# A change to a kernel

A Trainium2 kernel in raw Bass. Each change is traced through the code before it is run; then its result is given, and at the end why.

## The inputs

From the reference program:

~~~python
kernel_name = 'mk_seq_preln_d1_jaxref_r2_c3e78d'
~~~

The reference program's inputs, by name, type and shape:

~~~text
L0_attn_x: float32 [2, 8192, 512]
L0_attn_Wq: float32 [512, 512]
L0_attn_bq: float32 [512]
L0_attn_Wk: float32 [512, 512]
L0_attn_bk: float32 [512]
L0_attn_Wv: float32 [512, 512]
L0_attn_bv: float32 [512]
L0_attn_Wg1: float32 [512, 16]
L0_attn_bg1: float32 [16]
L0_attn_Wg2: float32 [16, 512]
L0_attn_bg2: float32 [512]
L0_ffn_router_w: float32 [64, 512]
L0_ffn_w_gate: float32 [64, 512, 384]
L0_ffn_w_up: float32 [64, 512, 384]
L0_ffn_w_down: float32 [64, 384, 512]
L0_ffn_ws_gate_up: float32 [512, 768]
L0_ffn_ws_down: float32 [384, 512]
~~~

## The kernel

This version passes the check below. Parts that the changes do not touch are left out, as marked.

~~~python
import math
from contextlib import ExitStack
import concourse.bass as bass
from concourse import mybir
ACT = mybir.ActivationFunctionType
ALU = mybir.AluOpType
AX = mybir.AxisListType
f32, f32r, bf16, i32 = mybir.dt.float32, mybir.dt.float32r, mybir.dt.bfloat16, mybir.dt.int32
P = 128
DIM = 512
KC = DIM // P
H, D = 16, 32
C = 64
# ... lines 14 to 18 left out
NTOK = BATCH * LEN
TB = 256
NT = TB // P
# ... lines 22 to 24 left out
NBLK = NTOK // TB
E, TOPK, CAP = 64, 8, 256
# ... lines 27 to 29 left out
ST = CAP // P
ROW = DIM + E
EPS = 1e-5
SCALE = 1.0 / math.sqrt(D)
NEG = -3.0e38
NOWHERE = 32768
GB = 4
WPART = KC * F
WCOLS = 3 * WPART
AHEAD = 4
EARLY = (slice(0, AHEAD + 1), slice(AHEAD + 1, E))
PIECES = ([slice(i * WPART // 2, (i + 1) * WPART // 2) for i in range(4)]
          + [slice(2 * WPART + i * DIM, 2 * WPART + (i + 1) * DIM) for i in range(FC)])
JOBS = {
# ... lines 44 to 47 left out
def jobs_back(job):
    bank, ahead = JOBS[job]
    mine = [j for j in ORDER if JOBS[j][0] == bank]
    at = mine.index(job)
    for back in range(1, 3 * len(mine)):
        turns, i = divmod(at - back, len(mine))
        yield mine[i], JOBS[mine[i]][1] + turns - ahead
class Event:
    def __init__(self, sem, n, early):
        self.sem, self.n, self.early = sem, n, early
    def after(self, block, k):
        return self.early + self.n * block + k + 1
class Turn:
    def __init__(self, pair, odd):
        self.pair, self.odd = pair, odd
    def value(self, event, k=None, back=0):
        k = event.n - 1 if k is None else k
        return self.pair * (2 * event.n) + event.after(self.odd - back, k)
    def next(self, n=1):
        return Turn(self.pair, self.odd + n)
    @property
    def exists(self):
        return not isinstance(self.pair, int) or 0 <= self.pair * 2 + self.odd < NBLK
    @property
    def buf(self):
        return self.odd % 2
def layer_kernel(nc, x, Wq, bq, Wk, bk, Wv, bv, Wg1, bg1, Wg2, bg2, router_w, w_gate, w_up, w_down,
                 ws_gate_up, ws_down, out):
    x_rows = x.rearrange("b l d -> (b l) d").rearrange("(n t p) d -> n p t d", t=NT, p=P)
    out_flat = out.rearrange("b l d -> (b l) d")
    out_rows = out_flat.rearrange("(n t p) d -> n p t d", t=NT, p=P)
    norm_dram = nc.dram_tensor("norm_rows", (NTOK, ROW), f32, kind="Internal").ap()
# ... lines 80 to 100 stand in the diff
        upto = sb("upto", [P, TB], bf16)
        neg_half = sb("neg_half", [P, NT])
        keep = sb("keep", [P, NBLK + 1])
        wq, wk, wv = ([sb(f"{n}{i}", [P, KC, DIM], f32r) for i in "hl"] for n in ("wq", "wk", "wv"))
        wsgu = [sb(f"wsgu{i}", [P, KC, 2 * F], f32r) for i in "hl"]
        wsd = [sb(f"wsd{i}", [P, FC, DIM], f32r) for i in "hl"]
        wg1 = [sb(f"wg1{i}", [P, KC, GP], f32r) for i in "hl"]
        wg2 = sb("wg2", [GP, DIM], f32r)
# ... lines 109 to 118 left out
        X = [sb(f"X{i}", [P, NT, DIM]) for i in range(2)]
# ... lines 120 to 124 left out
        XN = sb("XN", [P, NT, DIM])
# ... lines 126 to 131 left out
        AL = sb("AL", [P, KC, NS * PAD])
# ... lines 133 to 144 left out
        U = sb("U", [P, KC, D])
        R = sb("R", [P, NCH, KC, D])
        MX = [sb(f"MX{i}", [P, 8]) for i in range(2)]
        PR = [sb(f"PR{i}", [P, 8, C]) for i in range(2)]
# ... lines 149 to 153 left out
        X2 = sb("X2", [P, NT, DIM])
# ... lines 155 to 158 left out
        XR = sb("XR", [P, NT, ROW])
        LT = sb("LT", [2 * E, TB])
        LG = sb("LG", [P, NT, E])
        rmx = sb("rmx", [P, NT])
        PB = sb("PB", [P, NT, E])
        rsu = sb("rsu", [P, NT])
        rre = sb("rre", [P, NT])
        top = sb("top", [P, NT, 8])
        RP = sb("RP", [P, NT, E])
# ... lines 168 to 174 stand in the diff
        bank = [ctx.enter_context(nc.psum_tensor(f"bank{i}", [P, 512], f32)) for i in range(GB)]
        sa = ctx.enter_context(nc.psum_tensor("sa", [P, 2, 512], f32))
        pt_bank = ctx.enter_context(nc.psum_tensor("pt_bank", [P, 512], f32))
        ot_bank = ctx.enter_context(nc.psum_tensor("ot_bank", [P, 512], f32))
        begun = sem("begun")
        consts_made = sem("consts_made")
# ... lines 181 to 187 stand in the diff
        w_low = sem("w_low")
        pool_chain = sem("pool_chain")
        pe_apart, dve_apart, pool_apart = (sem(f"{e}_apart") for e in ("pe", "dve", "pool"))
        primed = []
        def event(name, n=1, ahead=1):
# ... lines 193 to 201 stand in the diff
        xn_ready = event("xn_ready")
        xt_filled = event("xt_filled", 2)
        xh_ready = event("xh_ready", 2)
        xl_ready = event("xl_ready", 2)
        g1_filled = event("g1_filled")
        g1_tanh = event("g1_tanh", 2)
        s1_made = event("s1_made")
# ... lines 209 to 254 left out
        rows_ready = event("rows_ready")
        pos_filled = event("pos_filled")
        pos_used = event("pos_used")
        counts_ready = event("counts_ready")
        gu_filled = event("gu_filled", 3)
        gu_tanh = event("gu_tanh", 3)
        gu_ready = event("gu_ready", 3)
        hh_ready = event("hh_ready", 3)
        hl_ready = event("hl_ready", 3)
        dn_filled = event("dn_filled", 2)
        out_ready = event("out_ready", 2)
        dve_chain = sem("dve_chain")
        READ = {"DK": (dk_used, 0), "G1": (g1_tanh, 1),
# ... lines 268 to 276 left out
        def bank_of(job):
            return bank[JOBS[job][0]]
        def pieces_of(w, chunks, width):
            return [w[:, 0:chunks, i:i + TB] for i in range(0, width, TB)]
        stages = [QT[0], QT[1], KT[0], KT[1], QD, KD, V, X2, KTok, AL, XN]
        staged = []
        for w, src, chunks, width in ((wq, Wq, KC, DIM), (wk, Wk, KC, DIM), (wv, Wv, KC, DIM),
                                      (wsgu, ws_gate_up, KC, 2 * F), (wsd, ws_down, FC, DIM)):
            rows = src.rearrange("(c p) n -> p c n", p=P)
            for i, (high, low) in enumerate(zip(pieces_of(w[0], chunks, width), pieces_of(w[1], chunks, width))):
                st = stages[len(staged)]
                st = (st[:, :, :].rearrange("p a b -> p (a b)")[:, 0:chunks * TB].rearrange("p (c n) -> p c n", c=chunks))
                staged.append((st, high, low, rows[:, :, i * TB:(i + 1) * TB]))
        wg2_f = OTs[0][:, :, :].rearrange("p a b -> p (a b)")
        wg1_f = XR[:, 1, 0:KC * GP].rearrange("p (c n) -> p c n", c=KC)
        rw = XR[0:E, 0, 0:DIM]
        staged.append((wg1_f, wg1[0][:, :, :], wg1[1][:, :, :], None))
        WEIGHT_DMAS = 5 + 3 * len(COPIES)
        piece_in = [sem(f"piece_in{i}") for i in range(len(staged) - 1)]
        block = ctx.enter_context(nc.Block())
        @block.sync
        def _(sp):
            def load_x(t):
                sp.dma_start(X[t.buf][:, :, :], x_rows[t.pair * 2 + t.odd, :, :, :]).then_inc(x_loaded.sem, 16)
            sp.wait_ge(begun, 1)
            load_x(Turn(0, 0))
            for (dst, _, _, src), come in zip(staged[:-1], piece_in):
                sp.dma_start(dst, src).then_inc(come, 16)
            sp.wait_ge(gate_clear, 1)
            for at in COPIES:
                sp.dma_start(wg1_f[:, :, at:at + GH], Wg1.rearrange("(c p) n -> p c n", p=P)).then_inc(weights_in, 16)
                sp.dma_start(wg2_f[at:at + GH, :], Wg2).then_inc(weights_in, 16)
                sp.dma_start(b1[at:at + GH, :], bg1.rearrange("(p o) -> p o", o=1)).then_inc(weights_in, 16)
            sp.dma_start(rw, router_w).then_inc(weights_in, 16)
            for dst, src in ((bq4, bq), (bk4, bk), (b2, bg2)):
                sp.dma_start(dst[:, :], src.rearrange("(c p) -> p c", p=P)).then_inc(weights_in, 16)
            sp.dma_start(bvb[:, :], bv.rearrange("(o n) -> o n", o=1).to_broadcast([P, DIM])).then_inc(weights_in, 16)
            load_x(Turn(0, 1))
            block_counts = counts_dram.rearrange("(e n) t -> n e t", n=NBLK)
            def turn(t, last):
                sp.wait_ge(x2_ready.sem, t.value(x2_ready))
                if not last:
                    load_x(Turn(t.pair, t.odd + 2))
                sp.wait_ge(rows_ready.sem, t.value(rows_ready))
                sp.dma_start(norm_rows[t.pair * 2 + t.odd, :, :, :], XR[:, :, :]).then_inc(rows_stored.sem, 16)
                sp.wait_ge(out_ready.sem, t.value(out_ready))
                sp.dma_start(out_rows[t.pair * 2 + t.odd, :, :, :], X2[:, :, :]).then_inc(out_stored.sem, 16)
                sp.wait_ge(counts_ready.sem, t.value(counts_ready))
                sp.dma_start(block_counts[t.pair * 2 + t.odd, :, :], CT[t.buf][:, :]).then_inc(counts_stored.sem, 16)
            with sp.Fori(0, NBLK // 2 - 1) as pair:
# ... lines 327 to 341 stand in the diff
            def link(ins):
                links[0] += 1
                ins.then_inc(pool_chain, 1)
                pool.wait_ge(pool_chain, links[0])
            for ev in primed:
                pool.sem_inc(ev.sem, ev.early)
            pool.sem_inc(begun, 1)
# ... lines 349 to 351 left out
            link(nc.gpsimd.memset(ident[:, :], 0.0))
            link(nc.gpsimd.affine_select(out=ident[:, :], in_=ident[:, :], compare_op=ALU.not_equal, fill=1.0,
                                         base=0, pattern=[[-1, P]], channel_multiplier=1))
            link(nc.gpsimd.memset(fold_ident[:, :], 0.0))
            for h in range(2):
                link(nc.gpsimd.affine_select(out=fold_ident[h * E:(h + 1) * E, :], in_=fold_ident[h * E:(h + 1) * E, :],
                                             compare_op=ALU.not_equal, fill=1.0, base=0, pattern=[[-1, E]],
                                             channel_multiplier=1))
            link(nc.gpsimd.memset(causal[:, :], 0.0))
            for h in range(2):
                link(nc.gpsimd.affine_select(out=causal[h * C:(h + 1) * C, :], in_=causal[h * C:(h + 1) * C, :],
                                             compare_op=ALU.is_ge, fill=NEG, base=0, pattern=[[-1, C]],
                                             channel_multiplier=1))
            link(nc.gpsimd.memset(decay_mask[:, :], math.sqrt(D)))
            for h in range(2):
                link(nc.gpsimd.affine_select(out=decay_mask[h * C:(h + 1) * C, :],
                                             in_=decay_mask[h * C:(h + 1) * C, :], compare_op=ALU.is_gt,
                                             fill=0.0, base=0, pattern=[[0, 2], [1, C]], channel_multiplier=-1))
            link(nc.gpsimd.memset(upto[:, :], 1.0))
            link(nc.gpsimd.affine_select(out=upto[:, 0:P], in_=upto[:, 0:P], compare_op=ALU.is_ge, fill=0.0,
                                         base=0, pattern=[[1, P]], channel_multiplier=-1))
# ... lines 373 to 375 left out
            link(nc.gpsimd.memset(keep[:, 0:NBLK:NBLK // BATCH], 0.0))
# ... lines 377 to 385 left out
            def bc(ap, n):
                return ap.unsqueeze(2).to_broadcast([ap.shape[0], ap.shape[1], n])
# ... lines 388 to 392 left out
            def unpair(t):
# ... lines 394 to 397 left out
                nc.gpsimd.tensor_tensor(inverse[:, :, 0:half], PV[:, :, :], running[:, :, HC:half:-1],
                                        ALU.mult).then_inc(folded.sem, 1)
                nc.gpsimd.tensor_tensor(inverse[:, :, half:HC], PV[:, :, ::-1], running[:, :, half:0:-1],
                                        ALU.mult).then_inc(folded.sem, 1)
            def fold(t):
                pool.wait_ge(qd_ready.sem, t.value(qd_ready, back=1))
                nc.gpsimd.tensor_tensor(r_mid[:, :].unsqueeze(2), halves(PV[:, :, 0:1]), halves(running[:, :, 1:2]),
                                        ALU.mult).then_inc(folded.sem, 1)
# ... lines 406 to 408 left out
                nc.gpsimd.tensor_tensor(first, first, bc(m, HC), ALU.mult).then_inc(folded.sem, 1)
                pool.wait_ge(folded.sem, t.value(folded, 2))
                first = halves(running[:, :, 0:HC])
                nc.gpsimd.tensor_tensor(first, first, bc(r_mid[:, :], HC), ALU.mult).then_inc(folded.sem, 1)
            def split(ap):
                return ap.rearrange("p c (s t) -> p (c s) t", t=HC)
            def decayed_q(t):
# ... lines 416 to 419 left out
                nc.gpsimd.tensor_tensor(split(QD[:, :, :]), split(QT[t.buf][:, :, :]), running[:, :, 0:HC],
                                        ALU.mult).then_inc(qd_ready.sem, 1)
            def decayed_k(t):
# ... lines 423 to 425 left out
                nc.gpsimd.tensor_tensor(KD[:, :, :], KT[t.buf][:, :, :], RI[:, :, :], ALU.mult).then_inc(kd_ready.sem, 1)
# ... lines 427 to 448 left out
        def _(act):
            def normalise(t):
                act.wait_ge(shift1_ready.sem, t.value(shift1_ready))
                act.wait_ge(xt_filled.sem, t.value(xt_filled, back=1))
                for k in range(NT):
                    ins = nc.scalar.activation(XN[:, k, :], X[t.buf][:, k, :], ACT.Identity, bias=sh1[:, k:k + 1],
                                               scale=rs1[:, k:k + 1])
                ins.then_inc(xn_ready.sem, 1)
            def xt_evac(t, k):
# ... lines 458 to 461 left out
                nc.scalar.activation(XT[0][:, 2 * k:2 * k + 2, :], XT_BANK[k].rearrange("p (a b) -> p a b", a=2),
                                     ACT.Copy).then_inc(xh_ready.sem, 1)
# ... lines 464 to 495 left out
            def exp(t, u):
                b = u % 2
                act.wait_ge(max_ready.sem, t.value(max_ready, u))
                for j in range(8):
                    ins = nc.scalar.activation(PR[b][:, j, :], PR[b][:, j, :], ACT.Exp, bias=MX[b][:, j:j + 1], scale=1.0,
                                               accum_out=SU[b][:, j:j + 1])
                ins.then_inc(exped.sem, 1)
# ... lines 503 to 509 left out
            def x2t(t, k):
                act.wait_ge(gu_filled.sem, t.value(gu_filled, back=1))
# ... lines 512 to 514 left out
            def hidden_high(t, m):
                act.wait_ge(gu_ready.sem, t.value(gu_ready, m))
                if m == 0:
                    act.wait_ge(dn_filled.sem, t.value(dn_filled, back=1))
# ... lines 519 to 654 left out
        def _(pe):
            seen = []
            def take(job, t):
                for name, at in jobs_back(job):
                    if t.next(at).exists:
                        ev, k = READ[name]
# ... lines 661 to 668 left out
            def both(pair, *at):
# ... lines 670 to 716 left out
            def state_updates(t, odd):
# ... lines 718 to 725 left out
                rows = slice(C * odd, C * odd + C)
# ... lines 727 to 734 left out
            def scores(t, u):
                tile, half = divmod(u, 2)
                q, k, qd, kd = QT[t.buf], KT[t.buf], QD, KD
                def inter(rs):
                    for gl in range(2):
                        for cc in range(2):
                            at = (2 * tile + cc) * C
                            for kh in range(2):
                                for r in rs:
                                    rows, g = slice(D * r, D * r + D), 2 * half + gl
# ... lines 745 to 750 left out
                def intra():
                    for gl in range(2):
                        for cc in range(2):
                            at = (2 * tile + cc) * C
                            for r in range(4):
                                rows, g = slice(D * r, D * r + D), 2 * half + gl
# ... lines 757 to 781 left out
            def outputs(t, u):
# ... lines 783 to 790 left out
                def intra(cc):
                    rows = slice(C * cc, C * cc + C)
# ... lines 793 to 1036 left out
        def _(dve):
            LINKS = 34
            links = [0, None]
            def link(ins):
                ins.then_inc(dve_chain, 1)
                links[0] += 1
                t = links[1]
                dve.wait_ge(dve_chain, links[0] if t is None else t.pair * (2 * LINKS) + (START + t.odd * LINKS + links[0]))
# ... lines 1045 to 1051 left out
            def norm1(t):
                dve.wait_ge(x_loaded.sem, t.value(x_loaded))
                for k in range(NT):
                    ins = v.bn_stats(st1[:, k, :], X[t.buf][:, k, :])
                link(ins)
                apart(dve, dve_apart)
                for k in range(NT):
                    ins = v.bn_aggr(mv1[:, k, :], st1[:, k, :])
# ... lines 1060 to 1075 left out
            def decays(t):
                dve.wait_ge(al_ready.sem, t.value(al_ready))
                for m in range(KC):
                    ins = v.tensor_tensor_scan(AL[:, m, :], AL[:, m, :], seg_start[:, :], 0.0, ALU.mult, ALU.add)
# ... lines 1080 to 1086 left out
            def inverse(t, k):
                part = PV[:, k * (KC * NS // 2):(k + 1) * (KC * NS // 2), :]
                ins = v.reciprocal(part, part)
# ... lines 1090 to 1099 left out
            def state(t, chunks):
                dve.wait_ge(dk_filled.sem, t.value(dk_filled))
                dve.wait_ge(ot_filled.sem, t.value(ot_filled, back=1))
                for c in chunks:
# ... lines 1104 to 1108 left out
                    ins = v.tensor_tensor(U[:, :, :], R[:, c, :, :], dk, ALU.add)
# ... lines 1110 to 1140 left out
            def weights(t, u):
# ... lines 1142 to 1172 left out
            def route_b(t):
# ... lines 1174 to 1178 left out
                for k in range(NT):
                    ins = v.max(top[:, k, :], PB[:, k, :])
                link(ins)
                apart(dve, dve_apart)
                for k in range(NT):
                    ins = v.match_replace(RP[:, k, :], top[:, k, :], PB[:, k, :], -1.0)
# ... lines 1185 to 1373 left out
            weights(Turn(0, 63), 0)
# ... lines 1375 to 1378 left out
            weights(Turn(0, 63), 1)
# ... lines 1380 to 1383 left out
            weights(Turn(0, 63), 2)
            residual(Turn(0, 63), 0)
            softmax_b(Turn(0, 63), 3)
            weights(Turn(0, 63), 3)
# ... lines 1388 to 1396 left out
            route_b(Turn(0, 63))
            hidden_low(Turn(0, 63), 0)
            hidden(Turn(0, 63), 1)
            route_rows(Turn(0, 63))
            hidden_low(Turn(0, 63), 1)
            hidden(Turn(0, 63), 2)
            hidden_low(Turn(0, 63), 2)
# ... lines 1404 to 1417 stand in the diff
        slot_no = sb("slot_no", [P, ST])
        first_row = sb("first_row", [P, E + AHEAD])
        blocks = sb("blocks", [P, E + AHEAD, ST])
        count_rows = sb("count_rows", [P, E + AHEAD, ST], i32)
        first_token = sb("first_token", [P, E + AHEAD, ST])
        count_at = [sb(f"count_at{i}", [P, ST], i32) for i in range(2)]
        CR = [sb(f"CR{i}", [P, ST, TB], bf16) for i in range(2)]
        BELOW = sb("BELOW", [P, ST, TB], bf16)
        in_block = sb("in_block", [P, ST])
# ... lines 1427 to 1429 left out
        XG = [sb(f"XG{i}", [P, ST, ROW + 1]) for i in range(2)]
        XH = [sb(f"XH{i}", [P, KC, CAP], f32r) for i in range(2)]
        XL = [sb(f"XL{i}", [P, KC, CAP], f32r) for i in range(2)]
        row_at = [sb(f"row_at{i}", [P, ST], i32) for i in range(2)]
        sum_at = [sb(f"sum_at{i}", [P, ST], i32) for i in range(2)]
        WC = [sb(f"WC{i}", [P, ST]) for i in range(2)]
        OG = [sb(f"OG{i}", [P, ST, DIM]) for i in range(2)]
        TG = sb("TGe", [P, CAP])
        WG = sb("WGe", [P, CAP])
        HF = sb("HF", [P, FC, CAP])
        HH = sb("HH", [P, FC, CAP], f32r)
        HL = sb("HL", [P, FC, CAP], f32r)
        bank = [ctx.enter_context(nc.psum_tensor(f"ebank{i}", [P, 512], f32)) for i in range(7)]
        TURN, HID, DOWN = (0, 1), (2, 3, 4), (5, 6)
        primed = []
# ... lines 1445 to 1458 stand in the diff
        below_ready = event("below_ready")
        in_block_ready = event("in_block_ready")
        listed = event("listed")
        row_at_ready = event("row_at_ready")
        sum_at_ready = event("sum_at_ready")
        wc_ready = event("wc_ready")
        gathered = [sem(f"rows_gathered{i}") for i in range(2)]
        nowhere_set = sem("nowhere_set")
        sums_out = Event(sem("sums_scattered"), 16 * ST, 16 * ST)
        added = Event(sem("added"), 1, 2)
        xe_filled = event("xe_filled", 2)
        xh_ready = event("xh_ready", 2)
        xl_ready = event("xl_ready", 2)
        wh_ready = event("wh_ready", len(PIECES))
        wl_ready = event("wl_ready", len(PIECES))
        gu_filled = event("e_gu_filled", 3)
        gu_tanh = event("e_gu_tanh", 3)
        hf_ready = event("hf_ready", 3)
        hh_ready = event("hh_ready", 3)
        hl_ready = event("hl_ready", 3)
        dn_filled = event("e_dn_filled", 2)
        sum_ready = event("sum_ready", 2, 2)
# ... lines 1481 to 1499 stand in the diff
                    load(t, pair * 2 + (odd + 2), split=t)
            t = Turn(E // 2 - 1, 0)
            load(t, 0, split=t)
            sp.wait_ge(w_in[0], 48 * (E // 2 + 1))
# ... lines 1504 to 1521 stand in the diff
                nc.gpsimd.tensor_copy(count_at[t.buf][:, :], column(count_rows, t)).then_inc(count_at_ready.sem, 1)
            def point_rows(t):
                pool.wait_ge(listed.sem, t.value(listed))
                nc.gpsimd.tensor_copy(row_at[t.buf][:, :], column(tokens, t)).then_inc(row_at_ready.sem, 1)
            def point_sums(t):
                nc.gpsimd.tensor_copy(sum_at[t.buf][:, :], column(tokens, t)).then_inc(sum_at_ready.sem, 1)
            def gather_counts(t):
                pool.wait_ge(count_at_ready.sem, t.value(count_at_ready))
                apart(pool, pool_apart)
                for k in range(ST):
                    nc.gpsimd.indirect_dma_start(
                        out=CR[t.buf][:, k, :], out_offset=None, in_=counts_dram,
                        in_offset=bass.IndirectOffsetOnAxis(ap=count_at[t.buf][:, k:k + 1], axis=0),
                        bounds_check=E * NBLK - 1, oob_is_err=False).then_inc(counts_in[t.buf], 16)
            def gather_rows(t):
                pool.wait_ge(row_at_ready.sem, t.value(row_at_ready))
                apart(pool, pool_apart)
                for k in range(ST):
                    nc.gpsimd.indirect_dma_start(
                        out=XG[t.buf][:, k, 0:ROW], out_offset=None, in_=norm_dram,
                        in_offset=bass.IndirectOffsetOnAxis(ap=row_at[t.buf][:, k:k + 1], axis=0), bounds_check=NTOK - 1,
                        oob_is_err=False).then_inc(gathered[t.buf], 16)
            def add_sums(t):
                pool.wait_ge(sum_at_ready.sem, t.value(sum_at_ready))
                pool.wait_ge(sums_out.sem, t.value(sums_out, back=1))
                pool.sem_inc(added.sem, 1)
                for k in range(ST):
                    pool.wait_ge(sum_ready.sem, t.value(sum_ready, k))
                    apart(pool, pool_apart)
                    nc.gpsimd.indirect_dma_start(
                        out=out_flat, out_offset=bass.IndirectOffsetOnAxis(ap=sum_at[t.buf][:, k:k + 1], axis=0),
                        in_=OG[t.buf][:, k, :], in_offset=None, bounds_check=NTOK - 1, oob_is_err=False,
                        compute_op=ALU.add).then_inc(sums_out.sem, 16)
            def add_nothing():
                nc.gpsimd.memset(sum_at[1][:, :], NOWHERE).then_inc(nowhere_set, 1)
                pool.wait_ge(nowhere_set, 1)
                apart(pool, pool_apart)
                for k in range(ST):
                    nc.gpsimd.indirect_dma_start(
                        out=out_flat, out_offset=bass.IndirectOffsetOnAxis(ap=sum_at[1][:, k:k + 1], axis=0),
# ... lines 1562 to 1578 stand in the diff
                    pool.wait_ge(xe_filled.sem, t.value(xe_filled))
                    pool.wait_ge(wc_ready.sem, t.value(wc_ready))
                    pool.wait_ge(gathered[t.buf], t.pair * (16 * ST) + 16 * ST)
                    if odd == 1:
                        pool.wait_ge(rows_known, 2)
                    apart(pool, pool_apart)
                    point_rows(t.next(2))
                    point_counts(t.next(AHEAD))
                    point_sums(t)
                    gather_rows(t.next(2))
                    gather_counts(t.next(AHEAD))
                    add_sums(t)
            pool.wait_ge(sums_out.sem, 16 * ST * (E + 1))
            pool.wait_ge(gathered[0], 16 * ST * (E // 2 + 1))
            pool.wait_ge(gathered[1], 16 * ST * (E // 2 + 1))
            pool.wait_ge(counts_in[0], 16 * ST * (E // 2 + 2))
            pool.wait_ge(counts_in[1], 16 * ST * (E // 2 + 2))
        @block.scalar
        def _(act):
            def xh(t):
                for k in range(ST):
                    act.wait_ge(xe_filled.sem, t.value(xe_filled, k))
                    nc.scalar.activation(XH[t.buf][:, :, k * P:(k + 1) * P], bank[TURN[k]][:, :].rearrange("p (c s) -> p c s", c=KC),
                                         ACT.Copy).then_inc(xh_ready.sem, 1)
            def split_high(t, i):
                if i == 0:
                    act.wait_ge(w_in[t.buf], t.pair * 48 + 48 * (t.odd // 2 + 1))
                cols = PIECES[i]
                nc.scalar.activation(WH[t.buf][:, cols], WS[t.buf][:, cols], ACT.Copy).then_inc(wh_ready.sem, 1)
            def hidden_high(t, m):
                act.wait_ge(hf_ready.sem, t.value(hf_ready, m))
                nc.scalar.activation(HH[:, m, :], HF[:, m, :], ACT.Copy).then_inc(hh_ready.sem, 1)
            def weigh(t):
                act.wait_ge(added.sem, t.value(added, back=2))
                act.wait_ge(wc_ready.sem, t.value(wc_ready))
                for k in range(ST):
# ... lines 1615 to 1620 stand in the diff
            with act.Fori(0, E // 2) as pair:
                for odd in range(2):
                    t = Turn(pair, odd)
                    act.wait_ge(dn_filled.sem, t.value(dn_filled, back=1))
                    for m in range(FC):
                        act.wait_ge(gu_filled.sem, t.value(gu_filled, m))
                        act.wait_ge(hf_ready.sem, t.value(hf_ready, m - 1) if m else t.value(hf_ready, back=1))
                        nc.scalar.activation(TG[:, :], bank[HID[m]][:, 0:CAP], ACT.Tanh, scale=0.5).then_inc(gu_tanh.sem, 1)
                        if m < 2:
                            split_high(t.next(), 2 * m)
                        hidden_high(t, m)
                        if m < 2:
                            split_high(t.next(), 2 * m + 1)
                    xh(t.next())
                    for i in range(4, len(PIECES)):
                        split_high(t.next(), i)
# ... lines 1637 to 1643 stand in the diff
                    pe.wait_ge(xl_ready.sem, t.value(xl_ready, k, back=1))
                    for c in range(KC):
                        last = nc.tensor.transpose(bank[TURN[k]][:, c * P:(c + 1) * P], XG[t.buf][:, k, c * P:(c + 1) * P], ident[:, :])
                    last.then_inc(xe_filled.sem, 1)
            turn_rows(Turn(0, 0))
            with pe.Fori(0, E // 2) as pair:
                for odd in range(2):
                    t = Turn(pair, odd)
                    pe.wait_ge(wl_ready.sem, t.value(wl_ready, 3))
                    pe.wait_ge(xl_ready.sem, t.value(xl_ready))
                    for m in range(FC):
                        pe.wait_ge(hf_ready.sem, t.value(hf_ready, m, back=1))
                        for a in range(2):
                            for c in range(KC):
                                at = a * WPART + c * F + m * P
                                high, low = WH[odd][:, at:at + P], WL[odd][:, at:at + P]
                                for i, (w, x) in enumerate(((high, XH), (high, XL), (low, XH))):
                                    last = nc.tensor.matmul(bank[HID[m]][:, a * CAP:(a + 1) * CAP], w, x[odd][:, c, :],
                                                            start=(c == 0 and i == 0), stop=(c == KC - 1 and i == 2))
                        last.then_inc(gu_filled.sem, 1)
                    turn_rows(t.next())
                    pe.wait_ge(wl_ready.sem, t.value(wl_ready))
                    for m, k in ((0, 0), (1, 0), (0, 1), (1, 1), (2, 0), (2, 1)):
                        if m == 0:
                            pe.wait_ge(sum_ready.sem, t.value(sum_ready, k, back=1))
                        if k == 0:
                            pe.wait_ge(hl_ready.sem, t.value(hl_ready, m))
                        at = 2 * WPART + m * DIM
                        high, low = HH[:, m, k * P:(k + 1) * P], HL[:, m, k * P:(k + 1) * P]
                        for i, (h, w) in enumerate(((high, WH), (high, WL), (low, WH))):
                            last = nc.tensor.matmul(bank[DOWN[k]][:, :], h, w[odd][:, at:at + DIM],
                                                    start=(m == 0 and i == 0), stop=(m == FC - 1 and i == 2))
                        if m == FC - 1:
                            last.then_inc(dn_filled.sem, 1)
        @block.vector
        def _(dve):
            v = nc.vector
            wg_ready = sem("wg_ready")
            def link(ins, so_far):
                ins.then_inc(list_chain, 1)
# ... lines 1684 to 1694 stand in the diff
                v.tensor_tensor(count_rows[:, experts, :], blocks[:, experts, :],
                                first_row[:, experts].unsqueeze(2).to_broadcast([P, n, ST]), ALU.add).then_inc(rows_known, 1)
            def list_tokens(t):
                dve.wait_ge(counts_in[t.buf], t.pair * (16 * ST) + 16 * ST * (t.odd // 2 + 1))
                for k in range(ST):
                    ins = v.tensor_scalar(BELOW[:, k, :], CR[t.buf][:, k, :], slot_no[:, k:k + 1], None, ALU.is_le)
                ins.then_inc(below_ready.sem, 1)
                dve.wait_ge(below_ready.sem, t.value(below_ready))
                v.tensor_reduce(in_block[:, :], BELOW[:, :, :], AX.X, ALU.add).then_inc(in_block_ready.sem, 1)
                dve.wait_ge(in_block_ready.sem, t.value(in_block_ready))
# ... lines 1705 to 1717 stand in the diff
                v.tensor_copy(WC[t.buf][:, :], XG[t.buf][:, :, bass.ds(t.pair * 2 + (DIM + t.odd), 1)]
                              .rearrange("p k o -> p (k o)")).then_inc(wc_ready.sem, 1)
                dve.wait_ge(wc_ready.sem, t.value(wc_ready))
            def split_low(t, i):
                dve.wait_ge(wh_ready.sem, t.value(wh_ready, i))
                cols = PIECES[i]
                v.tensor_tensor(WL[t.buf][:, cols], WS[t.buf][:, cols], WH[t.buf][:, cols].bitcast(f32),
                                ALU.subtract).then_inc(wl_ready.sem, 1)
            def xl(t):
                for k in range(ST):
                    dve.wait_ge(xh_ready.sem, t.value(xh_ready, k))
                    part = slice(k * P, (k + 1) * P)
                    v.tensor_tensor(XL[t.buf][:, :, part], bank[TURN[k]][:, :].rearrange("p (c s) -> p c s", c=KC),
                                    XH[t.buf][:, :, part].bitcast(f32), ALU.subtract).then_inc(xl_ready.sem, 1)
            def hidden_low(t, m):
                dve.wait_ge(hh_ready.sem, t.value(hh_ready, m))
                if m == 0:
# ... lines 1735 to 1740 stand in the diff
                split_low(Turn(0, 0), i)
            list_tokens(Turn(0, 2))
            xl(Turn(0, 0))
            take_weights(Turn(0, 0))
            find_blocks(1, 2 * ST)
            with dve.Fori(0, E // 2) as pair:
                for odd in range(2):
                    t = Turn(pair, odd)
                    for m in range(FC):
                        dve.wait_ge(gu_tanh.sem, t.value(gu_tanh, m))
                        b = bank[HID[m]]
                        v.scalar_tensor_tensor(WG[:, :], TG[:, :], 1.0, b[:, 0:CAP], ALU.add, ALU.mult).then_inc(wg_ready, 1)
                        dve.wait_ge(wg_ready, pair * 6 + (3 * odd + m + 1))
                        dve.wait_ge(hl_ready.sem, t.value(hl_ready, m, back=1))
                        v.scalar_tensor_tensor(HF[:, m, :], WG[:, :], 0.5, b[:, CAP:2 * CAP], ALU.mult,
                                               ALU.mult).then_inc(hf_ready.sem, 1)
                        dve.wait_ge(hf_ready.sem, t.value(hf_ready, m))
# ... lines 1758 to 1763 left out
                    for i in range(4, len(PIECES)):
                        split_low(t.next(), i)
                    take_weights(t.next())
                    list_tokens(t.next(AHEAD - 1))
# ... lines 1768 to 1770 left out
def kernel(**inputs):
# ... lines 1772 to 1777 left out
    for name in _INS:
        a = _np.ascontiguousarray(inputs[name])
        arrays[f"in_{name}_dram"] = a
        args.append(nc.dram_tensor(f"in_{name}_dram", a.shape, _mybir.dt.from_np(a.dtype), kind="ExternalInput").ap())
# ... lines 1782 to 1785 left out
~~~

## The check

Each version is built for the chip and then run in the instruction-level simulator with its race detector on. The run must end, and the outputs must be finite and agree with the reference within bounds. A version can fail by a data race, a semaphore race, a deadlock, NaN or inf, wrong values, a read of memory that it has not written, or a refusal by the build. The simulator fills memory that was never written with NaN and refuses most reads of bytes that still belong to an earlier tile.

## Change 1, to the kernel above

~~~diff
--- before.py
+++ after.py
@@ -80,21 +80,25 @@
     norm_rows = norm_dram.rearrange("(n t p) d -> n p t d", t=NT, p=P)
     counts_dram = nc.dram_tensor("token_counts", (E * NBLK, TB), bf16, kind="Internal").ap()
     ends_dram = nc.dram_tensor("block_ends", (E, NBLK), f32, kind="Internal").ap()
-    with nc.allow_non_contiguous_dma(reason="small weights and per-row pieces"):
+    with ExitStack() as both, nc.allow_non_contiguous_dma(reason="small weights and per-row pieces"):
+        ident = both.enter_context(nc.sbuf_tensor("ident", [P, P], f32))
+        ends = both.enter_context(nc.sbuf_tensor("ends", [E, NBLK + 1], f32))
+        stored = {n: Event(both.enter_context(nc.semaphore(f"{n}_stored")), 16, 16 * ahead)
+                  for n, ahead in (("rows", 1), ("out", 1), ("counts", 2))}
+        ends_stored = both.enter_context(nc.semaphore("ends_stored"))
         phase_tokens(nc, x_rows, Wq, bq, Wk, bk, Wv, bv, Wg1, bg1, Wg2, bg2, router_w,
-                     ws_gate_up, ws_down, out_rows, norm_rows, counts_dram, ends_dram)
-        phase_experts(nc, w_gate, w_up, w_down, out_flat, norm_dram, counts_dram, ends_dram)
+                     ws_gate_up, ws_down, out_rows, norm_rows, counts_dram, ends_dram, ident, ends, stored, ends_stored)
+        phase_experts(nc, w_gate, w_up, w_down, out_flat, norm_dram, counts_dram, ends_dram, ident, ends, stored, ends_stored)
 def apart(engine, done):
     engine.sem_inc(done, 1)
 def phase_tokens(nc, x_rows, Wq, bq, Wk, bk, Wv, bv, Wg1, bg1, Wg2, bg2, router_w, ws_gate_up,
-                 ws_down, out_rows, norm_rows, counts_dram, ends_dram):
+                 ws_down, out_rows, norm_rows, counts_dram, ends_dram, ident, ends, stored, ends_stored):
     ctx = ExitStack()
     with ctx:
         def sb(name, shape, dt=f32):
             return ctx.enter_context(nc.sbuf_tensor(name, shape, dt))
         def sem(name):
             return ctx.enter_context(nc.semaphore(name))
-        ident = sb("ident", [P, P])
         causal = sb("causal", [P, C])
         decay_mask = sb("decay_mask", [P, P])
         seg_start = sb("seg_start", [P, NS * PAD])
@@ -168,7 +172,6 @@
         M = sb("M", [P, NT, E], bf16)
         PW = sb("PW", [P, NT, E])
         CT = [sb(f"CT{i}", [E, TB], bf16) for i in range(2)]
-        ends = sb("ends", [E, NBLK + 1])
         TG = sb("TG", [P, TB])
         WG = sb("WG", [P, TB])
         HT = [sb(f"HT{i}", [P, FC, TB], f32r) for i in "hl"]
@@ -181,7 +184,6 @@
         consts_done = sem("consts_done")
         gate_clear = sem("gate_clear")
         weights_in = sem("weights_in")
-        ends_stored = sem("ends_stored")
         rw_turned = sem("rw_turned")
         rw_ready = sem("rw_ready")
         w_high = sem("w_high")
@@ -193,9 +195,8 @@
             primed.append(Event(sem(name), n, ahead * n))
             return primed[-1]
         x_loaded = event("x_loaded", 16)
-        rows_stored = event("rows_stored", 16)
-        out_stored = event("out_stored", 16)
-        counts_stored = event("counts_stored", 16, 2)
+        rows_stored, out_stored, counts_stored = stored["rows"], stored["out"], stored["counts"]
+        primed += [rows_stored, out_stored, counts_stored]
         var1_ready = event("var1_ready")
         rstd1_ready = event("rstd1_ready")
         shift1_ready = event("shift1_ready")
@@ -327,15 +328,21 @@
                 for odd in range(2):
                     turn(Turn(pair, odd), False)
             end = NBLK // 2 - 1
-            for odd in range(2):
-                turn(Turn(end, odd), True)
+            turn(Turn(end, 0), True)
+            t = Turn(end, 1)
+            sp.wait_ge(counts_ready.sem, t.value(counts_ready))
+            sp.dma_start(block_counts[NBLK - 1, :, :], CT[t.buf][:, :]).then_inc(counts_stored.sem, 16)
+            sp.wait_ge(pos_used.sem, t.value(pos_used))
+            sp.dma_start(ends_dram, ends[:, 1:NBLK + 1]).then_inc(ends_stored, 16)
+            sp.wait_ge(rows_ready.sem, t.value(rows_ready))
+            sp.dma_start(norm_rows[NBLK - 1, :, :, :], XR[:, :, :]).then_inc(rows_stored.sem, 16)
+            sp.wait_ge(out_ready.sem, t.value(out_ready))
+            sp.dma_start(out_rows[NBLK - 1, :, :, :], X2[:, :, :]).then_inc(out_stored.sem, 16)
             sp.wait_ge(x_loaded.sem, 16 * (NBLK + 1))
+            sp.wait_ge(counts_stored.sem, 16 * (NBLK + 2))
+            sp.wait_ge(ends_stored, 16)
             sp.wait_ge(rows_stored.sem, 16 * (NBLK + 1))
             sp.wait_ge(out_stored.sem, 16 * (NBLK + 1))
-            sp.wait_ge(counts_stored.sem, 16 * (NBLK + 2))
-            sp.wait_ge(pos_used.sem, NBLK + 1)
-            sp.dma_start(ends_dram, ends[:, 1:NBLK + 1]).then_inc(ends_stored, 16)
-            sp.wait_ge(ends_stored, 16)
         @block.gpsimd
         def _(pool):
             links = [0]
@@ -1404,14 +1411,15 @@
             route_c(Turn(0, 63))
             total(Turn(0, 63), 0)
             total(Turn(0, 63), 1)
-def phase_experts(nc, w_gate, w_up, w_down, out_flat, norm_dram, counts_dram, ends_dram):
+def phase_experts(nc, w_gate, w_up, w_down, out_flat, norm_dram, counts_dram, ends_dram, ident, ends, stored, ends_stored):
     ctx = ExitStack()
     with ctx:
         def sb(name, shape, dt=f32):
             return ctx.enter_context(nc.sbuf_tensor(name, shape, dt))
         def sem(name):
             return ctx.enter_context(nc.semaphore(name))
-        ident = sb("ident2", [P, P])
+        ones = sb("ones", [E, P])
+        own_ends = sb("own_ends", [E, AHEAD + 1, NBLK])
         tokens = sb("tokens", [P, E + AHEAD, ST], i32)
         ENDS = sb("ENDS", [P, E, NBLK])
         PAST = sb("PAST", [P, E, NBLK], bf16)
@@ -1445,14 +1453,16 @@
         def event(name, n=1, ahead=1):
             primed.append(Event(sem(name), n, ahead * n))
             return primed[-1]
-        ident_made = sem("ident_made")
-        ends_in = [sem(f"ends_in{i}") for i in range(2)]
+        ones_made = sem("ones_made")
+        own_ready = sem("own_ready")
+        ends_spread = sem("ends_spread")
+        ends_in = sem("ends_in")
+        counts_cleared = sem("counts_cleared")
         slots_numbered = sem("slots_numbered")
         rows_known = sem("rows_known")
         list_chain = sem("list_chain")
         pool_apart, dve_apart = sem("pool_apart2"), sem("dve_apart2")
         cleared = sem("cleared")
-        begun = sem("begun2")
         w_in = [sem(f"expert_weights_in{i}") for i in range(2)]
         count_at_ready = event("count_at_ready")
         counts_in = [sem(f"counts_gathered{i}") for i in range(2)]
@@ -1481,19 +1491,19 @@
         block = ctx.enter_context(nc.Block())
         @block.sync
         def _(sp):
-            sp.wait_ge(begun, 1)
-            for i, experts in enumerate(EARLY):
-                row = ends_dram[experts, :].rearrange("e n -> (e n)").rearrange("(o n) -> o n", o=1)
-                sp.dma_start(ENDS[:, experts, :].rearrange("p e n -> p (e n)"),
-                             row.to_broadcast([P, row.shape[1]])).then_inc(ends_in[i], 16)
+            experts = EARLY[1]
+            row = ends_dram[experts, :].rearrange("e n -> (e n)").rearrange("(o n) -> o n", o=1)
+            sp.dma_start(ENDS[:, experts, :].rearrange("p e n -> p (e n)"),
+                         row.to_broadcast([P, row.shape[1]])).then_inc(ends_in, 16)
             def load(t, e, split=None):
                 for i, (src, chunks) in enumerate(((w_gate, KC), (w_up, KC), (w_down, FC))):
                     if split:
                         sp.wait_ge(wl_ready.sem, split.value(wl_ready, (1, 3, 6)[i]))
                     sp.dma_start(WS[t.buf][:, i * WPART:(i + 1) * WPART].rearrange("p (c n) -> p c n", c=chunks),
                                  src.rearrange("e (c p) n -> e p c n", p=P)[e, :, :, :]).then_inc(w_in[t.buf], 16)
-            for odd in range(2):
-                load(Turn(0, odd), odd)
+            load(Turn(0, 0), 0)
+            sp.wait_ge(counts_in[0], 16 * ST)
+            load(Turn(0, 1), 1)
             with sp.Fori(0, E // 2 - 1) as pair:
                 for odd in range(2):
                     t = Turn(pair, odd)
@@ -1504,18 +1514,10 @@
             sp.wait_ge(w_in[1], 48 * (E // 2))
         @block.gpsimd
         def _(pool):
-            for ev in primed:
-                pool.sem_inc(ev.sem, ev.early)
-            pool.sem_inc(begun, 1)
-            nc.gpsimd.memset(ident[:, :], 0.0).then_inc(ident_made, 1)
-            pool.wait_ge(ident_made, 1)
-            nc.gpsimd.affine_select(out=ident[:, :], in_=ident[:, :], compare_op=ALU.not_equal, fill=1.0,
-                                    base=0, pattern=[[-1, P]], channel_multiplier=1).then_inc(ident_made, 1)
             nc.gpsimd.iota(slot_no[:, :], pattern=[[P, ST]], base=0, channel_multiplier=1,
                            allow_small_or_imprecise_dtypes=True).then_inc(slots_numbered, 1)
             nc.gpsimd.iota(first_row[:, :], pattern=[[NBLK, E + AHEAD]], base=0, channel_multiplier=0,
                            allow_small_or_imprecise_dtypes=True).then_inc(slots_numbered, 1)
-            pool.wait_ge(cleared, 1)
             def column(table, t):
                 return table[:, bass.ds(t.pair * 2 + t.odd, 1), :].rearrange("p o k -> p (o k)")
             def point_counts(t):
@@ -1562,17 +1564,18 @@
                         in_=OG[1][:, k, :], in_offset=None, bounds_check=NTOK - 1, oob_is_err=False,
                         compute_op=ALU.add).then_inc(sums_out.sem, 16)
                 pool.sem_inc(added.sem, added.early - 1)
-            add_nothing()
+            pool.wait_ge(counts_cleared, 1)
             pool.wait_ge(rows_known, 1)
             for e in range(2):
                 point_counts(Turn(0, e))
-            for e in range(2):
                 gather_counts(Turn(0, e))
+            pool.wait_ge(cleared, 1)
             for e in range(2):
                 point_rows(Turn(0, e))
                 point_counts(Turn(0, e + 2))
                 gather_rows(Turn(0, e))
                 gather_counts(Turn(0, e + 2))
+            add_nothing()
             with pool.Fori(0, E // 2) as pair:
                 for odd in range(2):
                     t = Turn(pair, odd)
@@ -1615,6 +1618,8 @@
                     act.wait_ge(dn_filled.sem, t.value(dn_filled, k))
                     nc.scalar.activation(OG[t.buf][:, k, :], bank[DOWN[k]][:, :], ACT.Copy,
                                          scale=WC[t.buf][:, k:k + 1]).then_inc(sum_ready.sem, 1)
+            for ev in primed:
+                act.sem_inc(ev.sem, ev.early)
             for i in range(len(PIECES)):
                 split_high(Turn(0, 0), i)
             xh(Turn(0, 0))
@@ -1637,7 +1642,9 @@
                     weigh(t)
         @block.tensor
         def _(pe):
-            pe.wait_ge(ident_made, 2)
+            pe.wait_ge(own_ready, 1)
+            nc.tensor.matmul(bank[HID[0]][:, 0:(AHEAD + 1) * NBLK], ones[:, :],
+                             own_ends[:, :, :].rearrange("p e n -> p (e n)"), start=True, stop=True).then_inc(ends_spread, 1)
             def turn_rows(t):
                 for k in range(ST):
                     pe.wait_ge(gathered[t.buf], t.pair * (16 * ST) + 16 * ST * (t.odd // 2 + 1))
@@ -1684,11 +1691,16 @@
                 dve.wait_ge(list_chain, so_far)
             def find_blocks(i, so_far):
                 experts, n = EARLY[i], EARLY[i].stop - EARLY[i].start
-                dve.wait_ge(ends_in[i], 16)
+                if i == 0:
+                    dve.wait_ge(ends_spread, 1)
+                    source = bank[HID[0]][:, 0:n * NBLK].rearrange("p (e n) -> p e n", e=n)
+                else:
+                    dve.wait_ge(ends_in, 16)
+                    source = ENDS[:, experts, :]
                 dve.wait_ge(slots_numbered, 2)
                 apart(dve, dve_apart)
                 for k in range(ST):
-                    link(v.tensor_scalar(PAST[:, experts, :], ENDS[:, experts, :], slot_no[:, k:k + 1], None, ALU.is_le),
+                    link(v.tensor_scalar(PAST[:, experts, :], source, slot_no[:, k:k + 1], None, ALU.is_le),
                          so_far + 2 * k + 1)
                     link(v.tensor_reduce(blocks[:, experts, k], PAST[:, experts, :], AX.X, ALU.add), so_far + 2 * k + 2)
                 v.tensor_scalar(first_token[:, experts, :], blocks[:, experts, :], float(TB), None, ALU.mult)
@@ -1705,13 +1717,16 @@
                 at = bass.ds(t.pair * 2 + t.odd, 1)
                 v.tensor_tensor(tokens[:, at, :].rearrange("p o k -> p (o k)"), in_block[:, :],
                                 first_token[:, at, :].rearrange("p o k -> p (o k)"), ALU.add).then_inc(listed.sem, 1)
-            for i in range(2):
-                v.memset(CR[i][:, :, :], 0.0)
+            v.memset(ones[:, :], 1.0).then_inc(ones_made, 1)
+            dve.wait_ge(ones_made, 1)
+            n = AHEAD + 1
+            v.tensor_tensor(own_ends[:, :, :], ends[:, 1:NBLK + 1].unsqueeze(1).to_broadcast([E, n, NBLK]),
+                            ident[0:E, 0:n].unsqueeze(2).to_broadcast([E, n, NBLK]), ALU.mult).then_inc(own_ready, 1)
             v.memset(count_rows[:, E:, :], NOWHERE)
             v.memset(first_token[:, E:, :], float(NOWHERE))
-            v.memset(OG[1][:, :, :], 0.0)
-            v.memset(XG[1][:, :, :], 0.0)
-            v.memset(XG[0][:, :, :], 0.0).then_inc(cleared, 1)
+            for i in range(2):
+                ins = v.memset(CR[i][:, :, :], 0.0)
+            ins.then_inc(counts_cleared, 1)
             def take_weights(t):
                 dve.wait_ge(gathered[t.buf], t.pair * (16 * ST) + 16 * ST * (t.odd // 2 + 1))
                 dve.wait_ge(sum_ready.sem, t.value(sum_ready, back=2))
@@ -1735,6 +1750,9 @@
                     dve.wait_ge(dn_filled.sem, t.value(dn_filled, back=1))
                 v.tensor_tensor(HL[:, m, :], HF[:, m, :], HH[:, m, :].bitcast(f32), ALU.subtract).then_inc(hl_ready.sem, 1)
             find_blocks(0, 0)
+            v.memset(XG[0][:, :, :], 0.0)
+            v.memset(XG[1][:, :, :], 0.0)
+            v.memset(OG[1][:, :, :], 0.0).then_inc(cleared, 1)
             for e in range(2):
                 list_tokens(Turn(0, e))
             for i in range(len(PIECES)):
~~~

### Trace

1. Hunks in order.
- `ident`, `ends`, the three `stored` events and `ends_stored` move to an outer stack and are passed to both phases. `primed` still gets the three events.
- Tail of sync in phase 1: the last turn is unrolled as counts, ends, rows, out, then the final waits.
- Phase 2 allocations: `ones` [64,128], `own_ends` [64,5,64], new semaphores; `ident2`, `ident_made` and `begun2` go.
- Sync in phase 2: only `EARLY[1]` is fetched into `ENDS`. The second weight load waits on `counts_in[0]`.
- Pool: priming and identity removed; `counts_cleared` and `cleared` waits placed separately; `add_nothing` moved after the first gathers.
- Scalar: primes the events.
- Tensor: one matmul into `bank[HID[0]]`.
- Vector: `own_ends` product, a PSUM source for `find_blocks(0)`, memsets reordered.

2. Phase 1 tail. `end` = 31, so `Turn(31, 1)` has block 63 and `buf` 1. The `pos_used` value is 31*2 + 1 + 1 + 1 = 65, equal to the old `NBLK + 1`. Is any final wait lost? `x2_ready` is missing for the last turn, but its store waits `out_ready`. The final waits keep 16*65 for rows and out, 16*66 for counts, and 16 for ends. Every store has landed before the phase ends. Could `ends` be written after `pos_used`? The old store waited for the same value, but only after `rows_ready`, `out_ready` and `counts_ready`. The new one has only `counts_ready` and `pos_used` in front. The writer of `ends` is left out, so nothing further rests on it.

3. Could this reorder deadlock? The counts of block 63 come from Vector work that must not need block 63's row or output store. The printed order is `route_rows`, later `route_c`, then `total`. A later store of rows can only hold up a following block, and there is none.

4. Matmul. `own_ends[e,j,n]` = `ends[e,n+1]` * `ident[e,j]`; summed over 64 partitions with ones this gives `ends[j,n+1]` on all 128 output partitions. Shapes: stationary [64,128], moving [64,320], output [128,320] fp32, 1280 bytes, inside one bank. Would a stale partition give 0*NaN? All 64 rows of `ends[:, 1:65]` were already being stored in full, so they are written. `ident` is made in phase 1 and stays allocated. `start=True` overwrites the output, and the values are small integers.

5. Who orders the operands? `ones` increments `ones_made`, Vector waits for it, and the product increments `own_ready`. Tensor waits `own_ready`. Both SBUF inputs of the product start at partition 0. The Vector read of PSUM in `find_blocks(0)` waits `ends_spread`; it has one PSUM tensor input, and the written `PAST` is in SBUF, so the bf16 output is legal.

6. Next Tensor write to `bank[HID[0]]`: it waits `wl_ready` >= 7 + 4 = 11. Those four increments come from `split_low`, which Vector issues after `find_blocks(0)` whose reads were linked and waited for. No collision on that bank. `turn_rows` writes banks 0 and 1 only.

7. Space in phase 2: `ones` adds 512 bytes and `own_ends` 1280; the shared `ends` adds 260. The large items (six weight buffers of 18,432 bytes, `ENDS` 16 KiB, `PAST` 8 KiB, XH/XL 16 KiB, XG about 9 KiB, OG 8 KiB, hidden 9 KiB and smaller ones) come to about 185 KiB if F = 384, below the roughly 208 KiB usable that the Trainium skill's page on SBUF gives.

8. Clears. `CR` memsets precede `counts_cleared`, waited for before `gather_counts(0)`. `count_rows[:, E:]` is earlier still. XG and OG[1] memsets end with `cleared`, waited for before `gather_rows(0)` and `add_nothing`. Padding rows that the first gather into each buffer skips are therefore zeros.

9. Pool trips. `point_counts(0)`, gather; `point_counts(1)`, gather. `count_at_ready` waits are 2 and 3, counting the prime. Is `count_at[0]` rewritten by `point_counts(2)` while gather 0 reads it? `point_rows(0)` first waits `listed`, after `list_tokens(0)` saw `counts_in[0]` >= 32. The same chain protects `CR[0]`. `count_rows` index 4 belongs to `EARLY[0]`, so `point_counts(t.next(4))` at trip 0 is served; trip 1 waits `rows_known` 2.

10. `add_nothing` late: `weigh(0)` waits `added` >= 1, which it supplies. `weigh(1)` waits 2, after `add_sums(0)`, which waits `sums_out` >= 32, so the zero DMA has finished reading `OG[1]` and `sum_at[1]`. Middle and last trips are unchanged.

11. Hang check at the start. Sync's second load needs `counts_in[0]` = 32, hence `find_blocks(0)`, the matmul, `own_ready`, `slots_numbered` and the Scalar prime. Scalar primes before waiting on `w_in[0]`, filled by the ungated first load. There is no cycle. Can that wait be filled by gather 2? Gather 2 follows `listed`, which follows the full 32.

12. Priming from Scalar. Producers must not outrun it. `wh_ready`, `xh_ready`, `gu_tanh`, `hh_ready` and `sum_ready` are Scalar's own. `xe_filled` needs `xl_ready` >= 1, primed after it. `wl_ready` and later events hang on Scalar outputs. `below_ready`, `in_block_ready` and `wc_ready` are waited for by their producer at the exact total, so a missing prime blocks it.

13. Is `listed` equally closed? Vector increments it in `list_tokens(0)` and `(1)`; Pool waits >= 2. The prime of `listed` follows that of `in_block_ready` on Scalar, so Vector is held only for the earlier primes. Formally, increments L0 and L1 could both precede the prime and meet the wait of 2. Formerly Pool primed before issuing the gathers, which fixed the order. Even in the odd case L0 has completed, so no data goes wrong; and Scalar's prime is one of its first instructions, while L0 needs a gather DMA of about 2 µs. Whether the detector rejects this theoretical alternative is the main doubt.

14. Weighing. Data paths, banks, shapes and counts all close. The riskiest new access is the PSUM read in `find_blocks(0)`, closed by `dve.wait_ge(ends_spread, 1)`. The remaining exposures are the unordered prime of `listed`, a possible semaphore race, and the unseen writer of `ends`. Neither is certain to fail, so a pass is the more likely forecast.

Verdict before the run: it passes the check (chance of passing: 66 in 100).

### Result

The version failed with a semaphore race.

~~~text
SemaphoreRace: DVE (I-28301) increments semaphore 215:listed from 2 to 3 and is not ordered after Pool (I-27606)'s wait for it >= 2, which can be met by Activation (I-27819) (incremented it to 1) and also by this update: on hardware the wait may pass after either.
~~~

## Trying a fix

Step 13 found this: DVE's 2 to 3 is its L1, Pool's wait for 2 is `point_rows(Turn(0, 0))`, and Activation's 1 is the prime. A repair can order Vector's first two lists after Scalar's prime; later lists already follow a `wh_ready` wait.

~~~diff
--- before.py
+++ after.py
@@ -1455,4 +1455,5 @@
             return primed[-1]
         ones_made = sem("ones_made")
+        begun = sem("begun2")
         own_ready = sem("own_ready")
         ends_spread = sem("ends_spread")
@@ -1621,4 +1622,5 @@
             for ev in primed:
                 act.sem_inc(ev.sem, ev.early)
+            act.sem_inc(begun, 1)
             for i in range(len(PIECES)):
                 split_high(Turn(0, 0), i)
@@ -1754,4 +1756,5 @@
             v.memset(XG[1][:, :, :], 0.0)
             v.memset(OG[1][:, :, :], 0.0).then_inc(cleared, 1)
+            dve.wait_ge(begun, 1)
             for e in range(2):
                 list_tokens(Turn(0, e))
~~~

`begun` rises after every prime on Scalar, and Vector waits for it before the first `list_tokens`. L1 then follows both increments that Pool's wait counts, the prime and L0. Scalar waits for nothing before `begun`, so no deadlock is added. One semaphore is added, and the numbering near 215 appears to leave room below 256. The other primed events have producers that wait on Scalar's later work or on exact totals; a hidden fault elsewhere remains possible. Chance of passing: 85 in 100.

The patched version passed the check.

The pass confirms that the race on `listed` is gone and the count of semaphores fits; the patched version was not run on a chip. The patch cures the fault: Vector's first two lists now wait for Scalar's primes, all of them, though the prime of `listed` was enough. Priming `listed` on Vector would also do. The forecast's list of producers misses `xe_filled`: its first turn waits neither for Scalar's later work nor for an exact total. It follows the prime of `xl_ready`, through `pe.wait_ge(xl_ready.sem, t.value(xl_ready, k, back=1))`, and in the patched version also `begun`, through the first list and the row gather that `turn_rows` waits for.

## Why change 1 failed

The rule behind the message: an increment that could itself meet a wait must be ordered after that wait, or after the increments that the wait counted. Before the change Pool primed ahead of the gathers that `list_tokens` waits for, which gave the second order.

By the code a chip would not be harmed here (not run): any two of the three increments include the first `list_tokens`, because Vector makes its two in order, so the rows are written when Pool passes. A late prime only delays Pool.

The trace in hindsight. Step 13 reached the exact pair and then let it go, on the ground that Scalar's prime "is one of its first instructions, while L0 needs a gather DMA of about 2 µs". A duration is not an order, and harmless data does not make the wait unambiguous; step 14 turned this into a pass.

The printed code decided it. After the change no wait puts Activation's prime of `listed` before Vector's first two increments; the first wait that does, on `wh_ready` in `split_low`, comes after both.

Step 13's conclusion about the data holds, as do the recounted values 65, 11, 2 and 3, and step 12's closures. The doubt about the unseen writer of `ends` was not the fault: the patched version keeps that tail of sync, and passes.

To carry over. When the initial increments of semaphores move to another engine, check for each wait that every increment it does not count, but that could meet it, is ordered after the wait, or after the prime and the other increments that it counts. An early position in a queue or a slow DMA on the other side is not such an order, even where the data would come out right.
